# A change to a kernel

A Trainium2 kernel in raw Bass. Each change is traced through the code before it is run; then its result is given, and at the end why.

## The inputs

From the reference program:

~~~python
kernel_name = 'mk_prb_d2_jaxref_r8_09b2d6'
~~~

The reference program's inputs, by name, type and shape:

~~~text
L0_attn_x: float32 [8, 512, 128]
L0_attn_norm_w: float32 [128]
L0_attn_Wq: float32 [128, 128]
L0_attn_Wk: float32 [128, 128]
L0_attn_Wv: float32 [128, 128]
L0_attn_Wqf: float32 [8, 16]
L0_attn_Wkf: float32 [8, 16]
L0_attn_Wout: float32 [256, 128]
L0_ffn_w1_w: float32 [512, 128]
L0_ffn_w1_s: float32 [512]
L0_ffn_w2_w: float32 [512, 128]
L0_ffn_w2_s: float32 [512]
L0_ffn_h1_w: float32 [512, 512]
L0_ffn_h1_s: float32 [512]
L0_ffn_h2_w: float32 [512, 512]
L0_ffn_h2_s: float32 [512]
L0_ffn_w3_w: float32 [128, 512]
L0_ffn_w3_s: float32 [128]
L1_attn_Wq: float32 [128, 128]
L1_attn_bq: float32 [128]
L1_attn_Wk: float32 [128, 128]
L1_attn_bk: float32 [128]
L1_attn_Wv: float32 [128, 128]
L1_attn_bv: float32 [128]
L1_attn_Wo: float32 [128, 128]
L1_attn_bo: float32 [128]
L1_attn_ln_gamma: float32 [128]
L1_attn_ln_beta: float32 [128]
L1_ffn_Wg: float32 [8, 128]
L1_ffn_W1: float32 [8, 128, 512]
L1_ffn_b1: float32 [8, 512]
L1_ffn_W2: float32 [8, 512, 128]
L1_ffn_b2: float32 [8, 128]
~~~

## The kernel

This version passes the check below. Parts that the changes do not touch are left out, as marked.

~~~python
from contextlib import ExitStack
import math
import concourse.bass as bass
from concourse import mybir
F32 = mybir.dt.float32
F32R = mybir.dt.float32r
BF16 = mybir.dt.bfloat16
I32 = mybir.dt.int32
U32 = mybir.dt.uint32
ALU = mybir.AluOpType
ACT = mybir.ActivationFunctionType
AX_X = mybir.AxisListType.X
P = 128
NB, T = 8, 512
FIRST, LAST = 0, NB - 1
NT = T // P
H, D = 16, 8
G, HG = 4, 4
ROWS = 32
FC = 4
E = 8
WIN = 64
WQ = P + WIN
LIN, CAUSAL, SLIDE = range(3)
# ... lines 25 to 30 left out
PROBS = 1280
SLIDE_AT = {j: WQ * j for j in range(NT)}
SLIDE_N = {j: min(WQ, T - P * j) for j in range(NT)}
SLOTS = 4
# ... lines 35 to 49 left out
def tri_units(tag):
    return [f"{tag}{u}" for p in range(H // 2) for u in (f"{2 * p}a", f"{2 * p}b", f"{2 * p + 1}a", f"{2 * p + 1}b", f"_{p}")]
def slide_units(tag):
    return [f"{tag}{h}{u}" for h in range(H) for u in "ab"]
GROUP = 10
PAIRS = G * GROUP
LIN_UNITS, CMAX_UNITS, CAUSAL_UNITS = tri_units("lin"), tri_units("cmax"), tri_units("causal")
# ... lines 57 to 59 left out
def maxima(before):
    sliding = [("smax", n) for n in range(len(SMAX_UNITS))]
    return sliding[:AHEAD] + [("cmax", n) for n in range(PAIRS)] + sliding[AHEAD:] if before else sliding
# ... lines 63 to 67 left out
    return 8 if before else 0
def turned_by(d):
    return {AHEAD + HALF + 2: 0, AHEAD + PAIRS + 2: 1}.get(d)
# ... lines 71 to 77 stand in the diff
    units, a = [], 0
    def score(a):
        n = a % PAIRS
# ... lines 81 to 85 left out
    for d, (kind, n) in enumerate(maxima(before)):
        while a < scores_by(before, d):
            units += score(a)
            a += 1
# ... lines 90 to 96 stand in the diff
        a += 1
    return units
def slide_order(before, this, after):
# ... lines 100 to 106 stand in the diff
        units += [f"cols{CAUSAL}"] if n == 13 and before else []
        units += [f"{which}{c}" for c in range(FC) for which in ("gate", "up")] if n == GATES_AT and after else []
        units += ["mixed_causal"] if n == 18 and before else []
# ... lines 110 to 117 stand in the diff
    units += ["h2_0"] if after else []
    units += ["mixed_first"] if this else []
    units += ["h2_1"] if after else []
    units += ["h2_2"] if after else []
    units += ["hT2", "k2", "q2", "xnT2", "v2", "logits"] if this else []
    units += ["h2_3"] if after else []
# ... lines 124 to 128 left out
def tail_order():
    units = ["prefix"]
    def score(n):
        return [CAUSAL_UNITS[n]] + ([f"rows{CAUSAL}_{CAUSAL_TURN[n]}"] if n in CAUSAL_TURN else [])
    for n in range(PAIRS):
        units += [CMAX_UNITS[n]] + (["gatesT"] if n == 15 else []) + (["causal_max0"] if n == HALF else [])
# ... lines 135 to 141 left out
BANKS = 7
def units_of(before, this, after):
    if this:
        return pairs_order(before) + slide_order(before, this, after) + dense_order(this, after)
    return tail_order() if before else slide_order(before, this, after) + dense_order(this, after)
UNITS = {part: units_of(*has) for part, has in PARTS.items()}
TAIL_BANKS = 3
def places_of(part, units):
    at, done, place, ring = 0, [0] * BANKS, {}, BANKS
    passed = "hT1" if units[0] == "hT1" else "h1_1" if "h1_1" in units else None
    for unit in units:
        if part == "tail" or (part, unit) == ("last", f"rows{SLIDE}_1"):
            ring = TAIL_BANKS
        at += -len(units) % BANKS if unit == passed else 0
        place[unit] = at % ring, done[at % ring]
        done[at % ring] += 1
        at += 1
    return place
PLACE = {part: places_of(part, units) for part, units in UNITS.items()}
def units_in(part, bank):
    return sum(at == bank for at, _ in PLACE[part].values())
# ... lines 163 to 168 left out
SHAPES = {
    "x": (NB, T, P), "wq": (P, P), "wqT": (P, P), "wk": (P, P), "wv": (P, P), "wqfT": (16, P), "wkfT": (16, P),
    "wout": (2, P, P), "norm_w": (P, 1),
    "w1T": (P, T), "w2T": (P, T), "h1T": (T, T), "h2T": (T, T), "w3T": (T, P),
# ... lines 173 to 177 left out
    "slot_q": (H, D, T), "slot_k": (H, D, T),
}
def build(nc, dram, out):
    with ExitStack() as ctx:
# ... lines 182 to 185 left out
        wq, wk, wv, wqm = (sb(n, [P, P]) for n in ("wq_s", "wk_s", "wv_s", "wqm_s"))
# ... lines 187 to 189 left out
        with ExitStack() as later:
            h1T, h2T = sb("h1T_high", [P, FC, T], F32R, later), sb("h2T_high", [P, FC, T], F32R, later)
        h1T_whole, h2T_whole = sb("h1T_s", [P, FC, T]), sb("h2T_s", [P, FC, T])
# ... lines 193 to 204 left out
        x_in, xa, xs, xn, hrow = (sb(n, [P, NT, P]) for n in ("x_in", "xa", "xs", "xn", "hrow"))
        xnT, hT = sb("xnT_s", [P, T]), sb("hT_s", [P, T])
        bn, mv, pw, rs = sb("bn", [P, NT, 6]), sb("mv", [P, NT, 2]), sb("pw", [P, 2, NT]), sb("rs", [P, 2, NT])
        Q2 = sb("Q2", [P, G, T], F32R)
        with ExitStack() as aside:
            K2b = sb("K2", [P, H, T], F32R, aside)
        whole_b = sb("whole_b", [P, H, T])[:, H // 2:H // 2 + FC, :]
        V1, V2 = (sb(n, [P, NT, G // 2, HG, 3 * (D + 1)]) for n in ("V1", "V2"))
        with ExitStack() as aside:
            high = sb("probs_high", [P, SLOTS, 2 * PROBS], F32R, aside)
# ... lines 215 to 225 left out
        gatesT = sb("gatesT_s", [P, T])
# ... lines 227 to 234 left out
        with ExitStack() as early:
            Q1, QM, K1 = sb("Q1", [P, G, T], F32R, early), sb("QM", [P, G, T], F32R, early), sb("K1", [P, H, T], F32R, early)
# ... lines 237 to 239 left out
        high_a, high_b = ([high[:, n + c // 2, LOW + T * (c % 2):LOW + T * (c % 2 + 1)] for c in range(FC)] for n in (0, 2))
        hidden_c = [probs[:, 2 + c // 3, T * (c % 3):T * (c % 3 + 1)] for c in range(FC)]
        spare = sb("spare", [P, T // 2])
        masked = [x.bitcast(BF16)[:, T * n:T * (n + 1)]
                  for x, parts in ((hT[:, :], 2), (xnT[:, :], 2), (hrow[:, :, :].rearrange("p t n -> p (t n)"), 2), (spare[:, :], 1)) for n in range(parts)]
        HALVES = {"k1": slice(0, H // 2), "k2": slice(H // 2, H)}
        low_a, low_h1 = [K1[:, c, :] for c in range(FC)], K1[:, FC:2 * FC, :]
        low_b, low_h2 = [K2b[:, H // 2 + c, :] for c in range(FC)], K2b[:, H // 2 + FC:H, :]
        whole_a = W2[:, 0:FC, :, :].rearrange("p e c n -> p e (c n)")
        work = h2T_whole[:, 2:FC, :].rearrange("p c t -> p (c t)")
        late = h1T_whole[:, :, :].rearrange("p c t -> p (c t)")
# ... lines 251 to 254 left out
        tile_hidden = [h2T_whole[:, n, :] for n in range(2)]
# ... lines 256 to 259 left out
        bank = [pb(f"bank{i}") for i in range(BANKS)]
        heads = pb("heads")
        scratch = {n: nc.dram_tensor(f"slots_of_{n}", (H, ROWS, T), F32, kind="Internal").ap() for n in ("q1", "k1", "qm1", "q2", "k2")}
        low_of = {n: nc.dram_tensor(f"low_of_{n}", (P, FC, T), F32, kind="Internal").ap() for n in ("h1", "h2")}
        sorted_rows = nc.dram_tensor("sorted_rows", (K2 * REGION, ROW), F32, kind="Internal").ap()
        counts = {
            "setup_weights": 0, "first_weights": 0, "gate_weights": 0, "masks_ready": 0, "h1_weights": 0, "h2_weights": 0, "later_weights": 0, "expert_weights": 0, "w3_scaled": 0,
            "cleared": 0, "halves_set": 0, "slots_set": 0, "slots2_set": 0, "keys1_cleared": 0, "keys2_cleared": 0, "setup_pe": 0, "setup_dve": 0, "setup_done": 0,
# ... lines 268 to 272 left out
            "slots_q1": 16, "slots_k1": PLACED, "slots_qm1": 16, "slots_q2": 16, "slots_k2": PLACED, "placed_c": 2 * PLACED, "placed_s": PLACED,
            "masked0": H // 2, "masked1": H // 2, "masked2": H // 2, "slide_edge": H // 2, "slide_middle": H // 2,
# ... lines 275 to 281 stand in the diff
        for n in range(XB):
            counts[f"tile_loaded{n}"] = 0
        for n in range(OB):
            counts[f"tile_added{n}"] = 0
        for n in range(BANKS):
            counts[f"full{n}"] = counts[f"taken{n}"] = 0
        S = {name: ctx.enter_context(nc.semaphore(name)) for name in counts}
# ... lines 289 to 291 left out
        def in_bank(run, unit):
            part, b = run
            at, n = PLACE[part][unit]
            n += units_before(part, at)
            if part == "steady":
                each = units_in(part, at)
# ... lines 298 to 322 left out
        slots_to = {"q1": Q1, "qm1": QM, "k1": K1, "q2": Q2, "k2": K2b}
        @block.sync
        def _(sp):
            sp.dma_start(x_in[:, :, :], x_v[0]).then_inc(S["x_loaded"], 16)
# ... lines 327 to 329 left out
            first_loads = [(norm_w[:, :], dram["norm_w"]), (wq[:, :], dram["wq"]), (wk[:, :], dram["wk"]), (wv[:, :], dram["wv"])]
# ... lines 331 to 364 left out
            def fetch(name, groups=slice(0, G), sem="slots", restored=False):
# ... lines 366 to 373 left out
            def save_low(name, low, made):
                sp.wait_ge(S["low_made"], made)
                sp.dma_start(low_of[name], low.bitcast(F32)).then_inc(S[f"low_saved_{name}"], 16)
            def load_low(name, low):
                sp.wait_ge(S[f"low_saved_{name}"], 16)
                sp.dma_start(low.bitcast(F32), low_of[name]).then_inc(S[f"low_{name}"], 16)
# ... lines 380 to 401 left out
            def load_x(after_norm_of, which):
# ... lines 403 to 405 left out
                sp.dma_start(x_in[:, :, :], x_v[which]).then_inc(S["x_loaded"], 16)
            def body(run, before, this, after):
# ... lines 408 to 418 left out
                if this and after:
                    sp.wait_ge(taken_sem(run, SLIDE_UNITS[GATES_AT]), taken_at(run, SLIDE_UNITS[GATES_AT]))
# ... lines 421 to 510 left out
        def _(pe):
# ... lines 512 to 525 left out
            def project_rows(run, unit, x, w, n=P):
                to = to_bank(run, unit)
                for t in range(NT):
                    mm = pe.matmul(to[:, t * n:(t + 1) * n], x[:, t * P:(t + 1) * P], w, start=True, stop=True)
                mm.then_inc(full_sem(run, unit), 1)
# ... lines 531 to 536 left out
            def dense_low(run, unit, layer, c, terms=range(3 * FC)):
                w, w_low, x, x_low = layer
                to = bank_of(run, unit) if terms[0] else to_bank(run, unit)
                for n in terms:
                    left, right = ((w, x), (w_low, x), (w, x_low))[n // FC]
                    mm = pe.matmul(to[:, :], left[:, n % FC, c * P:(c + 1) * P], right[n % FC], start=(n == 0), stop=(n == 3 * FC - 1))
                if terms[-1] == 3 * FC - 1:
                    mm.then_inc(full_sem(run, unit), 1)
# ... lines 545 to 582 left out
            def weigh(sequence, kind, g, other=None):
                V = V2 if kind == CAUSAL else V1
                if kind == SLIDE:
                    pe.wait_ge(S["slide_middle"], due("slide_middle", sequence, 2 * g + 2))
                    pe.wait_ge(S["slide_edge"], due("slide_edge", sequence, 2 * g + 2))
                else:
                    pe.wait_ge(S[f"masked{kind}"], due(f"masked{kind}", sequence, 2 * g + 2))
                if g == 2:
                    pe.wait_ge(S[f"heads_copied{kind}"], due(f"heads_copied{kind}", sequence, 1))
                elif g == 0 and other:
                    pe.wait_ge(S[f"heads_copied{other[0]}"], due(f"heads_copied{other[0]}", other[1], G // 2))
                starts, widths, head = (SLIDE_AT, SLIDE_N, NT * WQ) if kind == SLIDE else (TRI_AT, TRI_N, PROBS)
                first, n = (2 * (D + 1), D + 1) if g % 2 else (0, 2 * (D + 1))
                for j in range(NT):
                    for i in range(HG):
                        at = head * (i % 2) + starts[j]
                        mm = pe.matmul(heads[ROWS * i:ROWS * i + n, P * j:P * j + widths[j]],
                                       V[:, j, g // 2, i, first:first + n], slot_of(kind, 2 * g + i // 2)[:, at:at + widths[j]],
                                       start=(j == 0 and g % 2 == 0), stop=(j == NT - 1), skip_group_check=True)
                mm.then_inc(S[f"heads_out{kind}"], 1)
# ... lines 603 to 642 left out
            def prefix(run, now):
# ... lines 644 to 647 left out
                for t in range(NT):
                    at = (t + 1) * K2 * E
                    mm = pe.matmul(to[:, at:width].rearrange("p (t n) -> p t n", n=K2 * E), ones[:, :],
                                   picks[:, t, :].unsqueeze(1).to_broadcast([P, NT - t, K2 * E]), start=False, stop=t == NT - 1, skip_group_check=True)
                mm.then_inc(full_sem(run, "prefix"), 1)
            def turn_gates(run, sequence):
                pe.wait_ge(S["gated"], due("gated", sequence, 1))
                turn(run, "gatesT", lambda t: gates[:, t, :], rows=E)
            def pairs_stage(run, before):
                _, b = run
                now, previous = (b, 0), (b, -1)
                def linear(n):
                    tri_scores(run, LIN_UNITS, K1, QM, n)
                    if n in LIN_WEIGH:
                        weigh(now, LIN, LIN_WEIGH[n], (SLIDE, previous) if before else None)
                    if n in LIN_TURN:
                        turn_heads(run, now, LIN, LIN_TURN[n])
                def beside_causal(n):
                    if before:
                        causal(run, previous, n)
                    if n == 7:
                        weigh(now, LIN, 3)
# ... lines 670 to 673 left out
                    if before and n in CAUSAL_WEIGH:
                        weigh(previous, CAUSAL, CAUSAL_WEIGH[n], (LIN, now))
# ... lines 676 to 683 left out
                for d, (kind, n) in enumerate(maxima(before)):
# ... lines 685 to 693 left out
                    if (kind, n) == ("cmax", 0):
                        pe.wait_ge(S["slots_k2"], due("slots_k2", previous, PLACED))
                        pe.wait_ge(S["slots_q2"], due("slots_q2", previous, 16))
                    if (kind, n) == ("cmax", HALF):
                        pe.wait_ge(S["upper_k2"], due("upper_k2", previous, PLACED))
# ... lines 699 to 705 stand in the diff
                while a < 2 * PAIRS:
                    beside_causal(a - PAIRS)
                    a += 1
            def slide_stage(run, before, this, after):
# ... lines 710 to 713 left out
                for n in range(len(SLIDE_UNITS)):
                    if this:
                        slide_scores(run, n)
# ... lines 717 to 722 stand in the diff
                        weigh(previous, CAUSAL, 3)
                    if n == 8 and after:
                        wait_taken(run, "hT1")
                        project(run, "q1", wq[:, :], hT[:, :])
                        project(run, "k1", wk[:, :], hT[:, :])
                    if n == 10 and before:
                        turn_heads(run, previous, CAUSAL, 1)
                    if n == 10 and after:
                        if not this:
                            pe.wait_ge(S["setup_done"], 1)
                        project(run, "qm1", wqm[:, :], hT[:, :])
                    if n in SLIDE_WEIGH and this:
                        weigh(now, SLIDE, SLIDE_WEIGH[n], (CAUSAL, previous) if before else (LIN, now))
                    if n == 13 and before:
                        turn_attn(run, CAUSAL)
                    if n == GATES_AT and after:
                        wait_taken(run, "xnT1")
                        if not this:
                            pe.wait_ge(S["gate_weights"], 16 * GATE_LOADS)
                        for c in range(FC):
                            project(run, f"gate{c}", w1T[:, c * P:(c + 1) * P], xnT[:, :])
                            project(run, f"up{c}", w2T[:, c * P:(c + 1) * P], xnT[:, :])
                    if n == 18 and before:
                        mix_causal(run)
                    if n in SLIDE_TURN and this:
                        turn_heads(run, now, SLIDE, SLIDE_TURN[n])
            def first_dense(run):
# ... lines 750 to 752 left out
                whole = h1T_whole, h2T_whole
                dense(run, "h1_0", whole[0], hidden_a, 0)
                dense(run, "h1_1", whole[0], hidden_a, 1)
                project_rows(run, "v1", hT, wv[:, :])
                dense(run, "h1_2", whole[0], hidden_a, 2)
                dense(run, "h1_3", whole[0], hidden_a, 3)
# ... lines 759 to 763 left out
            def dense_stage(run, after):
                part, b = run
                now = (b, 0)
                layer1, layer2 = (h1T, low_h1, high_a, low_a), (h2T, low_h2, high_b, low_b)
                if after:
                    if part == "first":
                        pe.wait_ge(S["whole_split"], 2)
# ... lines 771 to 783 stand in the diff
                    dense_low(run, "h1_3", layer1, 3)
                turn_attn(run, SLIDE)
                if after:
                    for c in range(FC):
                        pe.wait_ge(S["b_high"], due("b_high", now, c + 1))
                        dense_low(run, "h2_0", layer2, 0, range(c, c + 1))
                    if part != "first":
                        pe.wait_ge(S["low_h2"], due("low_h2", (b, -1), 16))
                    dense_low(run, "h2_0", layer2, 0, range(FC, 2 * FC))
                    pe.wait_ge(S["b_low"], due("b_low", now, FC))
                    dense_low(run, "h2_0", layer2, 0, range(2 * FC, 3 * FC))
# ... lines 795 to 814 stand in the diff
                project_rows(run, "v2", hT, wv1[:, :])
                wait_taken(run, "xnT2")
                project_rows(run, "logits", xnT, wgT[:, :], E)
                if after:
                    dense_low(run, "h2_3", layer2, 3)
                else:
                    run_tiles(QUERIED, ROUTED)
            def tail_stage(run):
# ... lines 823 to 840 left out
                for n in range(PAIRS):
                    causal(run, previous, n)
                    if n in CAUSAL_WEIGH:
                        weigh(previous, CAUSAL, CAUSAL_WEIGH[n], (SLIDE, previous))
# ... lines 845 to 847 left out
                weigh(previous, CAUSAL, 3)
# ... lines 849 to 876 left out
            def begin_tiles(run):
                for at in range(TAIL_BANKS, BANKS):
                    pe.wait_ge(S[f"taken{at}"], units_before("tail", at))
# ... lines 880 to 890 left out
            pe.matmul(bank[BANKS - 2][:, 0:P], wqfT, wkfT, start=True, stop=True).then_inc(S["setup_pe"], 1)
            pe.wait_ge(S["setup_dve"], 1)
            pe.matmul(bank[BANKS - 2][:, P:2 * P], wqT, bdm, start=True, stop=True).then_inc(S["setup_pe"], 1)
# ... lines 894 to 912 left out
        def _(act):
# ... lines 914 to 972 left out
            def slide_stage(run, before, this, after):
# ... lines 974 to 976 left out
                for n in range(len(SLIDE_UNITS)):
                    if this:
                        p, at = n // 4, NT * WQ * (n % 4 // 2) + 2 * WQ * (n % 2)
# ... lines 980 to 982 left out
                    if n == 4 and after:
                        evacuate(run, "hT1", hT[:, :], ACT.Identity, scale=norm_w[:, 0:1]).then_inc(taken_sem(run, "hT1"), 1)
# ... lines 985 to 994 left out
                    if GATES_AT + 3 <= n < GATES_AT + 3 + FC and this and after:
                        c = n - GATES_AT - 3
                        act.wait_ge(taken_sem(run, f"up{c}"), taken_at(run, f"up{c}"))
                        act.activation(high_a[c], whole_a[:, c, :], ACT.Identity).then_inc(S["a_high"], 1)
            def dense_stage(run, this, after):
                part, b = run
                now = (b, 0)
                if after:
# ... lines 1003 to 1005 left out
                    if part == "first":
                        act.wait_ge(S["whole_split"], 2)
                    for c in range(FC):
                        if this:
                            evacuate(run, f"h1_{c}", high_b[c], ACT.Gelu, scale=sh1[:, c:c + 1]).then_inc(S["b_high"], 1)
# ... lines 1011 to 1018 left out
                if this:
                    evacuate(run, "hT2", hT[:, :], ACT.Identity, scale=gamma[:, 0:1], bias=beta[:, 0:1]).then_inc(taken_sem(run, "hT2"), 1)
# ... lines 1021 to 1026 left out
                    high, low = parts_of["q2"]
                    act.wait_ge(S["hi_q2"], due("hi_q2", now, 1))
                    for s in (0, 1):
                        act.dma_start(view[s], high.bitcast(F32)).then_inc(S["sent_q2"], 16)
# ... lines 1031 to 1033 left out
                    act.dma_start(view[2], low.bitcast(F32)).then_inc(S["sent_q2"], 16)
                    if not after:
                        run_tiles(MIXED, ROUTED)
                if after:
# ... lines 1038 to 1040 left out
                    act.wait_ge(taken_sem(run, "h2_3"), taken_at(run, "h2_3"))
                    act.sem_inc(S["hidden_ready"], 1)
# ... lines 1043 to 1058 left out
            for dst, src, sem in ((sh1[:, :], dram["sh1"], "h1_weights"), (h1T_whole[:, :, :], dram["h1T"].rearrange("(c p) n -> p c n", p=P), "h1_weights"),
# ... lines 1060 to 1081 left out
        def _(pool):
# ... lines 1083 to 1093 left out
            def mask_slide(run, p):
                last_unit = SLIDE_UNITS[4 * p + 3]
                pool.wait_ge(taken_sem(run, last_unit), taken_at(run, last_unit))
                tiles = slot_of(SLIDE, p)[:, 0:2 * NT * WQ].rearrange("p (n c) -> p n c", c=WQ)
# ... lines 1098 to 1102 left out
            def power(sequence, nth):
                pool.wait_ge(S[f"stats{nth}"], due(f"stats{nth}", sequence, 1))
                for n in (1, 0):
                    pool.tensor_tensor(rs[:, n, :], pw[:, n, :], half_neg[:, :], ALU.pow).then_inc(S[f"powered{nth}"], 1)
            def add_input(sequence):
                pool.wait_ge(S["xn1"], due("xn1", sequence, 1))
                pool.tensor_tensor(xa[:, :, :], x_in[:, :, :], xn[:, :, :], ALU.add).then_inc(S["xa_ready"], 1)
# ... lines 1110 to 1118 left out
            def send_row(now, n):
                if n == 0:
                    pool.wait_ge(S["gates_filled"], due("gates_filled", now, 1))
                    pool.wait_ge(S["placed"], due("placed", now, 1))
                pool.indirect_dma_start(out=sorted_rows, out_offset=bass.IndirectOffsetOnAxis(ap=slot_i[:, n:n + 1], axis=0),
                                        in_=rows[:, n // K2, n % K2, :], in_offset=None).then_inc(S["rows_sent"], 16)
# ... lines 1125 to 1135 left out
                                        in_=tile_out[:, i % OB, :], in_offset=None, bounds_check=NB * T - 1, oob_is_err=False,
                                        compute_op=ALU.add).then_inc(S[f"tile_added{i % OB}"], 16)
            def clear(keys, blocks):
# ... lines 1139 to 1175 stand in the diff
                        add_input(nxt)
                if after:
                    pool.wait_ge(full_sem(run, "h1_3"), full_at(run, "h1_3"))
                    clear(K1, HALVES["k1"]).then_inc(S["keys1_restored"], 1)
# ... lines 1180 to 1191 left out
                if after:
                    pool.wait_ge(full_sem(run, "h2_3"), full_at(run, "h2_3"))
                    clear(K2b, HALVES["k2"]).then_inc(S["keys2_restored"], 1)
# ... lines 1195 to 1222 left out
            pool.memset(K1[:, H // 2:H, :].bitcast(F32), 0.0).then_inc(S["keys1_cleared"], 1)
# ... lines 1224 to 1231 left out
            pool.memset(gatesT[:, :], 0.0).then_inc(S["cleared"], 1)
            set_routing()
# ... lines 1234 to 1240 stand in the diff
                body(("steady", b), *PARTS["steady"])
            body(("last", LAST), *PARTS["last"])
            gated = tiles_by(9) + 1
            for i in range(QUERIED, AT_MAXIMA):
                add_tile(i)
                if gated <= i < gated + NT * K2:
                    send_row((LAST, 0), i - gated)
            for p in range(H // 2):
# ... lines 1249 to 1252 left out
        def _(dve):
# ... lines 1254 to 1256 left out
            def stats(sequence, nth, src, eps_inner):
                for t in range(NT):
                    last = dve.bn_stats(bn[:, t, :], src[:, t, :])
                lap(f"norm{nth}_laps", sequence, 1, last)
                for t in range(NT):
                    last = dve.bn_aggr(mv[:, t, :], bn[:, t, :])
                lap(f"norm{nth}_laps", sequence, 2, last)
                dve.tensor_scalar(pw[:, 0, :], mv[:, :, 1], EPS_LN, None, ALU.add)
                dve.tensor_scalar(pw[:, 1, :], mv[:, :, 1], 1.0 + eps_inner, eps_inner * EPS_LN, ALU.mult, ALU.add)\
                    .then_inc(S[f"stats{nth}"], 1)
            def normalize(sequence, nth, src):
                for n, to, name in ((1, hrow, "hrow"), (0, xn, "xn")):
                    dve.wait_ge(S[f"powered{nth}"], due(f"powered{nth}", sequence, 2 - n))
                    for t in range(NT):
                        last = dve.tensor_scalar(to[:, t, :], src[:, t, :], mv[:, t, 0:1], rs[:, n, t:t + 1], ALU.subtract, ALU.mult)
                    last.then_inc(S[f"{name}{nth}"], 1)
            def first_stats(sequence):
                dve.wait_ge(S["x_loaded"], due("x_loaded", sequence, 16))
                stats(sequence, 1, x_in, EPS_RMS)
            def take(run, unit, to, view=lambda x: x[:, :]):
                dve.wait_ge(full_sem(run, unit), full_at(run, unit))
                dve.tensor_copy(to, view(bank_of(run, unit))).then_inc(taken_sem(run, unit), 1)
            def split_lo(run, sequence, name, bias=None):
                high, low = parts_of[name]
                dve.wait_ge(S[f"hi_{name}"], due(f"hi_{name}", sequence, 1))
                if bias is None:
                    ins = dve.tensor_tensor(low, bank_of(run, name)[:, :], high.bitcast(F32), ALU.subtract)
                else:
                    ins = dve.scalar_tensor_tensor(out=low, in0=bank_of(run, name)[:, :], scalar=bias, in1=high.bitcast(F32),
                                                   op0=ALU.add, op1=ALU.subtract)
                ins.then_inc(taken_sem(run, name), 1)
            def take_v1(run):
                dve.wait_ge(full_sem(run, "v1"), full_at(run, "v1"))
                to, heads_in = V1.rearrange("p t a i c -> p (t a) i c"), bank_of(run, "v1")[:, :].rearrange("p (n b i d) -> p n b i d", b=2, i=HG, d=D)
                for b in range(2):
                    first = (D + 1) * (b + 1)
                    last = dve.tensor_copy(to[:, :, :, first:first + D], heads_in[:, :, b])
                last.then_inc(taken_sem(run, "v1"), 1)
# ... lines 1295 to 1352 left out
            def mask_middle(run, p):
                last_unit = SLIDE_UNITS[4 * p + 3]
                dve.wait_ge(taken_sem(run, last_unit), taken_at(run, last_unit))
                middle = slot_of(SLIDE, p)[:, 0:2 * NT * WQ].rearrange("p (n c) -> p n c", c=WQ)[:, :, WIN:P]
                dve.tensor_tensor(middle, middle, slide_top[:, :].unsqueeze(1).to_broadcast([P, 2 * NT, WIN]), ALU.min).then_inc(S["slide_middle"], 1)
# ... lines 1358 to 1375 left out
            def place_rows(run, now):
# ... lines 1377 to 1385 left out
                dve.sem_inc(S["placed"], 1)
            def weigh_experts(now):
                wide, flat = by_expert(place[:, :, :]), by_expert(picks[:, 0:NT, :])
                dve.wait_ge(S["exped"], due("exped", now, 1))
                lap("choice_laps", now, 10, dve.scalar_tensor_tensor(out=exs[:, :, :], in0=rank[:, :, :], scalar=1.5, in1=ex[:, :, :], op0=ALU.is_lt, op1=ALU.mult))
                lap("choice_laps", now, 11, dve.tensor_reduce(gsum[:, :], exs[:, :, :], AX_X, ALU.add))
                lap("choice_laps", now, 12, dve.reciprocal(rsum[:, :], gsum[:, :]))
                dve.tensor_tensor(gates[:, :, :], exs[:, :, :], rsum[:, :].unsqueeze(2).to_broadcast([P, NT, E]), ALU.mult).then_inc(S["gated"], 1)
                dve.wait_ge(S["gated"], due("gated", now, 1))
                lap("choice_laps", now, 13, dve.tensor_tensor(wide, flat, gates[:, :, :].unsqueeze(2).to_broadcast([P, NT, K2, E]), ALU.mult))
                dve.tensor_reduce(rows[:, :, :, P], wide, AX_X, ALU.add).then_inc(S["gates_filled"], 1)
# ... lines 1397 to 1400 left out
            at, views = 0, []
# ... lines 1402 to 1430 left out
            def list_full(part):
# ... lines 1432 to 1440 left out
                if part == 2:
# ... lines 1442 to 1447 left out
                    dve.sem_inc(S["lists_ready"], 1)
            def list_rest(part):
# ... lines 1450 to 1458 left out
                if part == 2:
# ... lines 1460 to 1469 left out
                    dve.sem_inc(S["lists_ready"], 1)
# ... lines 1471 to 1493 left out
            def low_gate(now, c):
                dve.wait_ge(S["a_high"], due("a_high", now, c + 1))
                dve.tensor_tensor(low_a[c], whole_a[:, c, :], high_a[c].bitcast(F32), ALU.subtract).then_inc(S["a_low"], 1)
            def low_hidden(run, now, c):
                dve.wait_ge(S["b_high"], due("b_high", now, c + 1))
                dve.wait_ge(taken_sem(run, f"h1_{c}"), taken_at(run, f"h1_{c}"))
                dve.tensor_tensor(low_b[c], whole_b[:, c, :], high_b[c].bitcast(F32), ALU.subtract).then_inc(S["b_low"], 1)
            def take_gates(run):
                take(run, "gatesT", gatesT[0:E, :], lambda x: x[0:E, :])
            def pairs_stage(run, before, after):
                _, b = run
                now, previous = (b, 0), (b, -1)
                def beside_scores(a):
                    n = a % PAIRS
                    if a in LIN_TURN:
# ... lines 1509 to 1514 stand in the diff
                        divide_rows(run, previous, CAUSAL, CAUSAL_TURN[n])
                    if a == PAIRS + turned_at(before):
# ... lines 1517 to 1520 left out
                for d, (kind, n) in enumerate(maxima(before)):
# ... lines 1522 to 1524 left out
                    if d == third_at(before):
                        dve.wait_ge(S["xa_ready"], due("xa_ready", now, 1))
                        dve.wait_ge(full_sem(run, "third_layer"), full_at(run, "third_layer"))
# ... lines 1528 to 1539 stand in the diff
                while a < 2 * PAIRS:
                    beside_scores(a)
                    a += 1
# ... lines 1543 to 1555 stand in the diff
                    if n == 12 and before:
                        divide_rows(run, previous, CAUSAL, 1)
                    if n == 12 and after:
                        split_lo(run, nxt, "qm1")
                    if n == 15 and before:
                        take(run, f"cols{CAUSAL}", attnT[:, CAUSAL, :])
                    if n == 22 and this:
                        copy_heads(now, SLIDE, 0)
# ... lines 1564 to 1577 stand in the diff
                    mask_middle(run, H // 2 - 1)
            def dense_stage(run, this, after):
# ... lines 1580 to 1591 stand in the diff
                    divide_rows(run, now, SLIDE, 1)
                    if low:
                        low_hidden(run, now, 2)
                    take(run, f"cols{SLIDE}", attnT[:, SLIDE, :])
                    if low:
# ... lines 1597 to 1601 left out
                    dve.sem_inc(S["x1_ready"], 1)
# ... lines 1603 to 1609 left out
                    normalize(now, 2, x1)
# ... lines 1611 to 1616 left out
                    take(run, "xnT2", xnT[:, :])
                    take_v2(run)
                    take(run, "logits", lg[:, :, :], lambda x: x[:, 0:NT * E].rearrange("p (t e) -> p t e", e=E))
# ... lines 1620 to 1623 left out
            def tail_stage(run):
# ... lines 1625 to 1628 left out
                for n in range(PAIRS):
                    causal_max(run, n)
                    if n == 9:
                        weigh_experts(previous)
# ... lines 1633 to 1665 left out
            dve.tensor_tensor(bdm, bank[BANKS - 2][:, 0:P], blocks, ALU.mult).then_inc(S["setup_dve"], 1)
            normalize((0, 0), 1, x_in)
            dve.wait_ge(S["setup_pe"], 2)
            dve.tensor_copy(wqm[:, :], bank[BANKS - 2][:, P:2 * P]).then_inc(S["setup_done"], 1)
            dve.memset(K1[:, 0:H // 2, :].bitcast(F32), 0.0).then_inc(S["keys1_cleared"], 1)
# ... lines 1671 to 1690 left out
def lay_out(i):
# ... lines 1692 to 1694 left out
    def chunks(a):
# ... lines 1696 to 1701 left out
    return {
        "x": c(i["L0_attn_x"]), "wq": c(i["L0_attn_Wq"]), "wqT": c(np.transpose(i["L0_attn_Wq"])), "wk": c(i["L0_attn_Wk"]),
        "wv": c(i["L0_attn_Wv"]), "wqfT": c(np.tile(np.transpose(i["L0_attn_Wqf"]), (1, H))),
# ... lines 1705 to 1729 left out
~~~

## The check

Each version is built for the chip and then run in the instruction-level simulator with its race detector on. The run must end, and the outputs must be finite and agree with the reference within bounds. A version can fail by a data race, a semaphore race, a deadlock, NaN or inf, wrong values, a read of memory that it has not written, or a refusal by the build. The simulator fills memory that was never written with NaN and refuses most reads of bytes that still belong to an earlier tile.

## Change 1, to the kernel above

~~~diff
--- before.py
+++ after.py
@@ -71,7 +71,7 @@
 LIN_WEIGH, LIN_TURN = {16: 0, 26: 1, 36: 2}, {33: 0}
 CAUSAL_WEIGH, CAUSAL_TURN = {16: 0, 26: 1, 36: 2}, {33: 0}
 GATES_AT = len(SLIDE_UNITS) // 2 - 1
-SLIDE_WEIGH, SLIDE_TURN = {12: 0, 20: 1, 30: 2}, {25: 0}
+SLIDE_WEIGH, SLIDE_TURN = {12: 0, 20: 1}, {25: 0}
 def turned_at(before):
     return 31 if before else 0
 def pairs_order(before):
@@ -90,7 +90,7 @@
         units += ["third_layer"] if d == third_at(before) else []
         units += [(SMAX_UNITS if kind == "smax" else CMAX_UNITS)[n]]
         units += ["prefix"] if d == 5 and before else []
-        units += ["gatesT"] if (kind, n) == ("cmax", 7) else []
+        units += ["gatesT"] if (kind, n) == ("cmax", 14) else []
         units += [f"causal_max{turned_by(d)}"] if before and turned_by(d) is not None else []
     while a < 2 * PAIRS:
         units += score(a)
@@ -100,7 +100,8 @@
     units = []
     for n in range(len(SLIDE_UNITS)):
         units += [SLIDE_UNITS[n]] if this else []
-        units += ["hT1", "xnT1"] if n == 4 and after else []
+        units += ["hT1"] if n == 4 and after else []
+        units += ["xnT1"] if n == 7 and after else []
         units += ["q1", "k1"] if n == 8 and after else []
         units += [f"rows{CAUSAL}_1"] if n == 10 and before else []
         units += ["qm1"] if n == 10 and after else []
@@ -110,8 +111,8 @@
         units += [f"rows{SLIDE}_{SLIDE_TURN[n]}"] if n in SLIDE_TURN and this else []
     return units
 def dense_order(this, after):
-    units = ["h1_0"] if after else []
-    units += ["h1_1", "v1", "h1_2"] if after else []
+    units = (["h1_0", "v1"] if this else ["h1_0"]) if after else []
+    units += (["h1_1", "h1_2"] if this else ["h1_1", "v1", "h1_2"]) if after else []
     units += [f"rows{SLIDE}_1"] if this else []
     units += ["h1_3"] if after else []
     units += [f"cols{SLIDE}"] if this else []
@@ -275,7 +276,7 @@
             "heads_out0": G, "heads_out1": G, "heads_out2": G, "heads_copied0": G // 2, "heads_copied1": G // 2, "heads_copied2": G // 2,
             "x1_ready": 1, "shifted": 1, "exped": 1, "gated": 1, "picked": 1, "placed": 1, "rows_filled": 2, "gates_filled": 1,
             "token_laps": 1, "hidden_ready": 1, "third_added": 1, "rows_sent": NT * K2 * 16,
-            "low_made": 0, "whole_split": 0, "split_laps": 0, "low_saved_h1": 0, "low_saved_h2": 0, "a_high": FC, "a_low": FC, "b_high": FC, "b_low": FC, "low_h1": 16, "low_h2": 16,
+            "low_made": 0, "whole_split": 0, "high_copied": 0, "low_saved_h1": 0, "low_saved_h2": 0, "a_high": FC, "a_low": FC, "b_high": FC, "b_low": FC, "low_h1": 16, "low_h2": 16,
             "keys1_restored": 1, "keys2_restored": 1, "upper_k1": PLACED, "upper_k2": PLACED, "placed_last": 0, "upper_q2": 0, "routing_set": 0, "after_sent": 0, "pads_sent": 0, "pads_counted": 0, "list_laps": 0, "lists_ready": 0,
             "tile_staged": 0, "tile_turned": 0, "tile_xT_ready": 0, "tile_hidden_full": 0, "tile_gelu": 0, "tile_out_full": 0, "tile_weighed": 0,
         }
@@ -699,7 +700,7 @@
                     slide_max(run, n) if kind == "smax" else causal_max(run, n)
                     if d == 5 and before:
                         prefix(run, previous)
-                    if (kind, n) == ("cmax", 7):
+                    if (kind, n) == ("cmax", 14):
                         turn_gates(run, previous)
                     if before and turned_by(d) is not None:
                         turn_causal_max(run, turned_by(d))
@@ -717,6 +718,7 @@
                     if n == 4 and after:
                         pe.wait_ge(S["hrow1"], due("hrow1", nxt, 1))
                         turn(run, "hT1", lambda t: hrow[:, t, :])
+                    if n == 7 and after:
                         pe.wait_ge(S["xn1"], due("xn1", nxt, 1))
                         turn(run, "xnT1", lambda t: xn[:, t, :])
                     if n == 6 and before:
@@ -771,13 +773,14 @@
                     pe.wait_ge(S["low_h1"], due("low_h1", now, 16))
                     pe.wait_ge(S["a_high"], due("a_high", now, FC))
                     dense_low(run, "h1_0", layer1, 0, range(2 * FC))
+                    project_rows(run, "v1", hT, wv[:, :])
                     pe.wait_ge(S["a_low"], due("a_low", now, FC))
                     dense_low(run, "h1_0", layer1, 0, range(2 * FC, 3 * FC))
+                weigh(now, SLIDE, 2)
                 if after:
                     dense_low(run, "h1_1", layer1, 1)
                 weigh(now, SLIDE, 3)
                 if after:
-                    project_rows(run, "v1", hT, wv[:, :])
                     dense_low(run, "h1_2", layer1, 2)
                 turn_heads(run, now, SLIDE, 1)
                 if after:
@@ -795,20 +798,18 @@
                 mix_first(run)
                 if after:
                     dense_low(run, "h2_1", layer2, 1)
-                    dense_low(run, "h2_2", layer2, 2, range(6))
+                    dense_low(run, "h2_2", layer2, 2, range(9))
                 else:
                     begin_tiles(run)
                     run_tiles(0, MIXED)
                 pe.wait_ge(S["hrow2"], due("hrow2", now, 1))
                 turn(run, "hT2", lambda t: hrow[:, t, :])
                 if after:
-                    dense_low(run, "h2_2", layer2, 2, range(6, 9))
+                    dense_low(run, "h2_2", layer2, 2, range(9, 3 * FC))
                 wait_taken(run, "hT2")
                 project(run, "k2", wk1[:, :], hT[:, :])
                 project(run, "q2", wq1[:, :], hT[:, :])
-                if after:
-                    dense_low(run, "h2_2", layer2, 2, range(9, 3 * FC))
-                else:
+                if not after:
                     run_tiles(MIXED, QUERIED)
                 pe.wait_ge(S["xn2"], due("xn2", now, 1))
                 turn(run, "xnT2", lambda t: xn[:, t, :])
@@ -1139,37 +1140,54 @@
                 for n in range(blocks.start, blocks.stop):
                     last = pool.memset(keys[:, n, :].bitcast(F32), 0.0)
                 return last
-            def split_weights(nth, w, to, high, low, last):
+            def wait_whole(last):
                 opening = ("opening", -1)
                 pool.wait_ge(full_sem(opening, last), full_at(opening, last))
+            def copy_high(nth, w, high):
                 for c in range(FC):
                     last = pool.tensor_copy(high[:, c, :], w[:, c, :])
-                last.then_inc(S["split_laps"], 1)
-                pool.wait_ge(S["split_laps"], 2 * nth - 1)
-                for c in range(FC):
+                last.then_inc(S["high_copied"], 1)
+                pool.wait_ge(S["high_copied"], nth)
+            def subtract_high(w, high, low, chunks):
+                for c in chunks:
                     last = pool.tensor_tensor(low[:, c, :], w[:, c, :], high[:, c, :].bitcast(F32), ALU.subtract)
-                last.then_inc(S["low_made"], 1)
+                return last
+            def put_high(nth, to, high):
                 pool.wait_ge(S["low_made"], nth)
                 for c in range(FC):
                     last = pool.tensor_copy(to[:, c, :], high[:, c, :].bitcast(F32))
                 last.then_inc(S["whole_split"], 1)
-                pool.sem_inc(S["split_laps"], 1)
+            def beside_masks(p):
+                high = K2b[:, H // 2:H // 2 + FC, :]
+                if p == 0:
+                    wait_whole("h2_3")
+                    copy_high(2, h2T_whole, high)
+                if p == 2:
+                    subtract_high(h2T_whole, high, low_h2, range(3))
+                if p == 4:
+                    subtract_high(h2T_whole, high, low_h2, range(3, FC)).then_inc(S["low_made"], 1)
+                    put_high(2, h2T, high)
+                if p == 5:
+                    pool.wait_ge(S["low_saved_h1"], 16)
+                    clear(K2b, slice(0, FC))
+                if p == 6:
+                    clear(K2b, slice(FC, H // 2)).then_inc(S["keys2_cleared"], 1)
             def body(run, before, this, after):
                 _, b = run
                 now, nxt, previous = (b, 0), (b, 1), (b, -1)
                 for p in range(H // 2):
                     mask_tri(run, now, LIN, LIN_UNITS, p)
-                    if before:
-                        send_row(previous, p)
+                    if before and p >= 2:
+                        send_row(previous, p - 2)
+                    if not before:
+                        beside_masks(p)
                 for p in range(H // 2):
                     if p == 7 and after:
                         power(nxt, 1)
                     if before:
                         mask_tri(run, previous, CAUSAL, CAUSAL_UNITS, p)
-                if not before:
-                    split_weights(2, h2T_whole, h2T, K2b[:, H // 2:H // 2 + FC, :], low_h2, "h2_3")
-                    pool.wait_ge(S["low_saved_h1"], 16)
-                    clear(K2b, slice(0, H // 2)).then_inc(S["keys2_cleared"], 1)
+                        if p < 2:
+                            send_row(previous, H // 2 - 2 + p)
                 for p in range(H // 2):
                     mask_slide(run, p)
                     if p == 1 and after:
@@ -1234,7 +1252,10 @@
             pool.wait_ge(S["later_weights"], 16 * LATER_LOADS)
             pool.tensor_tensor(w3T[:, :, :], w3T[:, :, :], s3.unsqueeze(1).to_broadcast([P, FC, P]), ALU.mult).then_inc(S["w3_scaled"], 1)
             send_after()
-            split_weights(1, h1T_whole, h1T, K2b[:, 0:FC, :], K2b[:, FC:2 * FC, :], "h1_3")
+            wait_whole("h1_3")
+            copy_high(1, h1T_whole, K2b[:, 0:FC, :])
+            subtract_high(h1T_whole, K2b[:, 0:FC, :], K2b[:, FC:2 * FC, :], range(FC)).then_inc(S["low_made"], 1)
+            put_high(1, h1T, K2b[:, 0:FC, :])
             pool.wait_ge(S["masks_ready"], 1)
             body(("first", FIRST), *PARTS["first"])
             for b in range(1, LAST):
@@ -1509,6 +1530,8 @@
                         divide_rows(run, now, LIN, LIN_TURN[a])
                     if a == PAIRS + 15:
                         divide_rows(run, now, LIN, 1)
+                        if not before:
+                            normalize((b, 1), 1, x_in)
                     if a == PAIRS + 21:
                         take(run, f"cols{LIN}", attnT[:, LIN, :])
                     if a >= PAIRS and n in CAUSAL_TURN and before:
@@ -1528,12 +1551,12 @@
                         dve.sem_inc(S["third_added"], 1)
                         dve.tensor_tensor(xs[:, :, :], bank_of(run, "third_layer")[:, :].rearrange("p (t n) -> p t n", n=P), xa[:, :, :], ALU.add)\
                             .then_inc(taken_sem(run, "third_layer"), 1)
-                        if before:
-                            weigh_experts(previous)
                     slide_max(run, n) if kind == "smax" else causal_max(run, n)
                     if d == 5 and before:
                         place_rows(run, previous)
-                    if (kind, n) == ("cmax", 7):
+                    if (kind, n) == ("cmax", 4):
+                        weigh_experts(previous)
+                    if (kind, n) == ("cmax", 14):
                         take_gates(run)
                     if before and turned_by(d) is not None:
                         negate_max(run, f"causal_max{turned_by(d)}", mrow_c[turned_by(d)])
@@ -1543,13 +1566,13 @@
             def slide_stage(run, before, this, after):
                 _, b = run
                 now, nxt, previous = (b, 0), (b, 1), (b, -1)
-                if after and this:
+                if before and after:
                     normalize(nxt, 1, x_in)
                 for n in range(len(SLIDE_UNITS)):
-                    if n == 6 and after:
-                        take(run, "xnT1", xnT[:, :])
                     if n == 8 and before:
                         copy_heads(previous, CAUSAL, 1)
+                    if n == 8 and after:
+                        take(run, "xnT1", xnT[:, :])
                     if n == 9 and after:
                         split_lo(run, nxt, "q1")
                         split_lo(run, nxt, "k1")
@@ -1564,14 +1587,14 @@
                     if GATES_AT < n <= GATES_AT + FC and after:
                         c = n - GATES_AT - 1
                         gate(run, c, whole_a[:, c, :] if this else hidden_a[c])
+                    if n % 4 == 2 and n > 2 and this:
+                        mask_middle(run, n // 4 - 1)
                     if n == 26 and this:
                         divide_rows(run, now, SLIDE, 0)
                     if n == 19 and before:
                         add_mixed(run, previous)
-                    if n % 4 == 2 and n > 2 and this:
-                        mask_middle(run, n // 4 - 1)
-                    if GATES_AT + 12 <= n < GATES_AT + 12 + FC and this and after:
-                        low_gate(now, n - GATES_AT - 12)
+                    if GATES_AT + 10 <= n < GATES_AT + 10 + FC and this and after:
+                        low_gate(now, n - GATES_AT - 10)
                     if n in LISTED and not after:
                         list_full(LISTED[n])
                 if this:
@@ -1580,12 +1603,12 @@
                 _, b = run
                 now, nxt = (b, 0), (b, 1)
                 low = this and after
+                if after:
+                    take_v1(run)
                 if this:
                     if low:
                         low_hidden(run, now, 0)
                     copy_heads(now, SLIDE, 1)
-                if after:
-                    take_v1(run)
                 if this:
                     if low:
                         low_hidden(run, now, 1)
~~~

### Trace

**Step 1, inventory of hunks.**
- `SLIDE_WEIGH` loses `30: 2`: PE reads of `V1` and probs, writes to `heads`.
- `pairs_order`: `gatesT` goes from cmax 7 to 14 (bank places).
- `slide_order`: `xnT1` goes from n 4 to 7.
- `dense_order`: with `this`, `v1` follows `h1_0`.
- Counts: `split_laps` becomes `high_copied`.
- PE: `turn_gates` at 14, and the `xnT1` turn at n 7.
- PE `dense_stage`: `v1` is projected inside `h1_0`, and `weigh(now, SLIDE, 2)` is added. The `h2_2` term ranges change.
- Pool: the weight split is cut into parts beside the masks (`K2b`, `h2T`, `low_made`, `keys2_cleared`). `send_row` is shifted by two.
- Pool opening: the same split for h1.
- DVE: early `normalize` in "first"; `weigh_experts` at cmax 4; `take_gates` at 14; `xnT1` taken at n 8; `mask_middle` placed earlier; `low_gate` two units earlier.
- DVE `dense_stage`: `take_v1` comes before `low_hidden` and `copy_heads`.

**Step 2, unit order against PE order.** Does `places_of` still agree with the PE? With `this and after`, the units are `h1_0, v1, h1_1, h1_2, rows, h1_3`. The PE opens `h1_0` with `range(2 * FC)`, writes `v1`, finishes `h1_0` with `range(2 * FC, 3 * FC)`, then does `h1_1`. `to_bank` is called only when `terms[0]` is 0, so the finishing call stays in its own bank, and adjacent units sit in different banks of the seven. The accumulation flags stay right: `start=(n == 0)` comes once. In the opening (`this` false), `first_dense` runs `h1_0, h1_1, v1, h1_2`, which matches its branch.

**Step 3, the moved `weigh` of group 2.** It waits for `slide_middle` and `slide_edge` at 6, and for `heads_copied2` at 1. `mask_middle(5)` is issued at n = 26 and `copy_heads(now, SLIDE, 0)` at n = 22, both before the DVE's dense part. Pool's `mask_slide` waits only on `taken_sem`. The call is outside `if after`, so "last" keeps all four `heads_out2` increments. No count is lost.

**Step 4, what that `weigh` reads.** `V = V2 if kind == CAUSAL else V1`, so SLIDE reads `V1[:, j, g // 2, i, first:first + n]`. For g = 2 that is half 1, columns 0:18; for g = 3 it is half 1, columns 18:27. `V1` is one tensor `[P, NT, G // 2, HG, 27]` with no copy per sequence.

**Step 5, who writes `V1`.** `take_v1` is printed whole: it waits `full_sem(run, "v1")`, then for b = 0 and 1 copies into `to[:, :, :, first:first + D]`, with first = 9 and 18. It covers all t, both halves a, and all i: columns 9:17 and 18:26 of everything. The source is the projection of `hT`, which holds the next sequence since `hT1`. Is anything holding this write back until SLIDE groups 2 and 3 have read?

**Step 6, the order before and after.** Before, the PE ran group 2 at n = 30, then `weigh(now, SLIDE, 3)`, and only then projected `v1`. PE matmuls complete in program order by the Trainium skill's TensorE page, so `full` of `v1` implied that both reads were done. The DVE also passed `copy_heads(now, SLIDE, 1)`, which comes after those groups, before `take_v1`.

Now the PE issues:
- `dense_low(h1_0, range(2 * FC))`
- `project_rows(run, "v1", ...)`, which raises `full`
- `wait_ge(S["a_low"], ...)` and four more matmuls
- `weigh(now, SLIDE, 2)`
- `h1_1`, then `weigh(now, SLIDE, 3)`

The DVE, after `mask_middle(run, H // 2 - 1)`, starts `dense_stage` with `take_v1(run)`. Its only wait is met when `v1` is full, which is ahead of both weighs.

**Step 7, is there an order the other way?** If the weighs waited on `take_v1`, the result would be wrong values and not a race. `weigh` 2 waits on `slide_middle` 6, `slide_edge` 6 and `heads_copied2` 1, all incremented by instructions other than `take_v1`. `a_low` comes from `low_gate` at n = 25 to 28, before `take_v1`. `h1_1` needs the bank used seven units earlier, not that of `v1`, which is one unit earlier. `weigh` 3 waits `slide_middle` 8, from `mask_middle(7)`, still before `take_v1` on the DVE. No edge exists either way. The DVE writes `V1` while the PE reads the same bytes as stationary operands. The first instance is in part "first", and each steady run repeats it. If the write lands first, groups 2 and 3 use the next sequence's values.

**Step 8, Pool split.** `copy_high(2)` waits `high_copied` 2, since the opening brought it to 1. `low_made` rises on the p = 4 subtraction and `put_high(2)` waits for 2. The lower blocks of `K2b` are cleared at p = 5 after `low_saved_h1` 16, so the DMA has finished reading. `keys2_cleared` still comes once here. `whole_split` reaches 2. It closes.

**Step 9, `send_row`.** p = 2 to 7 sends 0 to 5; p = 0 and 1 of the causal loop send 6 and 7. Eight in all, `NT * K2`. `gates_filled` is awaited at n = 0, and `weigh_experts` still raises it, at cmax 4, before `take_gates` at 14.

**Step 10, early `normalize`.** In "first", the DVE at a = PAIRS + 15 waits `powered1`. Pool gives that at p = 7 of its second loop, after LIN masks whose PE work is issued without the DVE passing that point. `hrow` bytes also back some of `masked`; those uses are left out, so this is not decided.

**Step 11, `xnT1`, `low_gate` and `h2_2`.** The PE turns `xnT1` at n = 7, the DVE takes it at 8, and the PE reads it at 15. `low_gate(0)` at n = 25 waits `a_high` 1, which the ACT issues at n = 18. `h2_2` splits into 0:9 and 9:12, all twelve terms once.

**Step 12, weighing.** The one certain fault is the unordered DVE write of `V1` against the PE reads in SLIDE groups 2 and 3. It holds on every schedule, and a race detector should report it before any comparison of outputs. Wrong values would be the second face of the same fault. The forecast is a data race on `V1`.

Verdict before the run: it fails with a data race (chance of passing: 4 in 100).

### Result

The version failed with a data race.

~~~text
RaceCondition: Single-core race (core 0)
WRITE(V1) without proper synchronization with prior op READ(V1) which is PE instruction #414, but this WRITE is only synchronized with PE instructions through #409.
Prior Instruction I-2707 :  PE Matmult wait:S[heads_copied2]>=1 out=[dt.float32@heads_set:[[512, 18], [1, 192]]] in=[dt.float32@probs_set:[[10240, 128], [1, 192]], dt.float32@V1_set+108:[[864, 128], [1, 18]]] start_tensor_calc=True stop_tensor_calc=False tile_size=(128, 32) tile_position=(0, 0) 
Current Instruction I-16492 : DVE TensorCopy wait:S[full5]>=21 out=[dt.float32@V1_set+9:[[864, 128], [27, 32], [1, 8]]] in=[dt.float32@bank5_set:[[512, 128], [64, 8], [1, 32]]] 
~~~

## Trying a fix

Steps 6 and 7 found this fault. READ(V1), PE #414 at `V1_set+108`, opens SLIDE group 2; the DVE write at `V1_set+9` is `take_v1`, whose `full5>=21` covers PE only through #409. Projecting `v1` after both weighs, still before the `a_low` wait, supplies the order.

~~~diff
--- before.py
+++ after.py
@@ -774,12 +774,11 @@
                     pe.wait_ge(S["a_high"], due("a_high", now, FC))
                     dense_low(run, "h1_0", layer1, 0, range(2 * FC))
+                weigh(now, SLIDE, 2)
+                weigh(now, SLIDE, 3)
+                if after:
                     project_rows(run, "v1", hT, wv[:, :])
                     pe.wait_ge(S["a_low"], due("a_low", now, FC))
                     dense_low(run, "h1_0", layer1, 0, range(2 * FC, 3 * FC))
-                weigh(now, SLIDE, 2)
-                if after:
                     dense_low(run, "h1_1", layer1, 1)
-                weigh(now, SLIDE, 3)
-                if after:
                     dense_low(run, "h1_2", layer1, 2)
                 turn_heads(run, now, SLIDE, 1)
~~~

The `full` of `v1` now follows both reads of `V1`. Unit order and counts stay. The skip at `h1_1` can give it the bank of `v1`, so delaying `take_v1` past `copy_heads` could deadlock; here `take_v1` waits on no later PE work. Group 3 needs `slide_middle` and `slide_edge` at 8, both raised ahead of the DVE and Pool dense work. The main risk is a fault in the Pool split, early `normalize` or steady runs that this race hid. Chance of passing: 77 in 100.

The patched version passed the check.

The run confirms that `project_rows` for `v1` after both weighs closes the race; the patched version was not run on a chip. It cures the fault: the wait in `take_v1` now covers both reads. It gives up `h1_1` between the weighs, and `v1` before group 2. Another place is the old one, after group 3, with `dense_order` put back, which drops the early `v1`. Separate hunks are not proven.

## Why change 1 failed

A buffer without a copy per sequence may be overwritten only after its last read. The rule comes from the architecture page of the Trainium skill: engines run in parallel unless a semaphore orders them. Before the change, the PE's in-order completion protected these lines, since `v1` was projected after group 3. A chip would be harmed, since groups 2 and 3 could use the next sequence's values.

The trace in hindsight. The forecast was right, and steps 5 to 7 decided it.

Step 7 is false in "`h1_1` needs the bank used seven units earlier, not that of `v1`, which is one unit earlier": `at += -len(units) % BANKS if unit == passed else 0` applies at `h1_1`, so it lies 1 to 7 places after `v1`. Step 2's "adjacent units sit in different banks of the seven" fails the same way where the skip is 6, which puts `h1_1` 7 places after `v1` and in its bank. There `h1_1` must wait until `take_v1` has emptied the bank (the body of `to_bank` is left out), so group 3, issued after `h1_1`, reads after the write. For group 3, step 7's "No edge exists either way" and step 12's "unordered" are then false: it gets the next sequence's values on every schedule, with no race. The race on group 2 stands regardless, as that weigh precedes `h1_1`.

Step 8 is inexact in "The lower blocks of `K2b` are cleared at p = 5": p = 5 clears only `slice(0, FC)`, and `slice(FC, H // 2)`, which holds the low part of h1, is cleared at p = 6. Both come after the wait for `low_saved_h1`, so its conclusion stands.

Step 10 rested on left-out lines. The patched version keeps that early `normalize` and passes, so the check found no fault there. The trace named no second fault.

To carry over. When a projection is moved ahead of reads of the buffer its result will overwrite, check that the copy on the other engine still waits for the last of those reads, and that any later copy does not hold a PSUM bank which work before those reads needs.
